# A change to a kernel

A Trainium2 kernel in raw Bass. Each change is traced through the code before it is run; then its result is given, and at the end why.

## The inputs

The reference program's inputs, by name, type and shape:

~~~text
x: float32 [6250, 128]
src: int32 [200000]
dst: int32 [200000]
edge_type_32: int32 [200000]
edge_weight: float32 [200000]
edge_weight1: float32 [200000, 1]
L0_gnn_W1: float32 [128, 256]
L0_gnn_b1: float32 [128]
L0_gnn_W2: float32 [128, 256]
L0_gnn_b2: float32 [128]
L1_gnn_weight: float32 [8, 128, 128]
L1_gnn_w_comp: float32 [32, 8]
L1_gnn_bias_param: float32 [128]
~~~

## The kernel

This version passes the check below. Parts that the changes do not touch are left out, as marked.

~~~python
import numpy as np
import concourse.bass as bass
from concourse import mybir
from contextlib import ExitStack
P = 128
N, E, D = 6250, 200000, 128
RELS, BASES = 32, 8
NBLK = -(-N // P)
NPAD = NBLK * P
NFULL = N // P
NREST = N - NFULL * P
HI = NPAD // P
TBLK = 13
TILES = 1568
# ... lines 15 to 23 left out
BATCH = 16
RING1 = 32
BY_ACT = 8
BY_POOL = 5
ON_DVE = BATCH - BY_POOL
ROW_GROUPS = [range(0, 5), range(5, 11), range(11, 18), range(18, 25)]
BY_SIGN = ROW_GROUPS[2][0]
SPAN = 8
STEP_TILES = 10
UNIT_TILES = 5
PARTS_OF_STEP = [(0, UNIT_TILES), (UNIT_TILES, STEP_TILES)]
HELD_UNITS = 7
HELD = HELD_UNITS * UNIT_TILES
BASIS = BASES * SPAN
REGION = 398
CLASSES = 7
CLASS_BLOCKS = NBLK // CLASSES
CLASS_TILES = 60
PER = 4
ROUNDS_SORTED = CLASS_TILES // PER
# ... lines 44 to 46 left out
WIDE = 42
WIDE_BASIS = BASES * WIDE
STEPS = (TILES - REGION) // STEP_TILES
RING_BLOCKS = 4
RING_NODES = RING_BLOCKS * P
RING_G = RING_NODES + SPAN
RING_S = RING_NODES + WIDE
# ... lines 54 to 59 left out
CHUNKS = []
for first, sizes, bank0 in PASSES:
    at = first
# ... lines 63 to 71 left out
OUT_CHUNKS = [(at, min(OUT_BLOCKS, NBLK - at)) for at in range(0, NBLK, OUT_BLOCKS)]
BLOCK_TILES = E // N
LATEST = 20
EARLIEST = LATEST + 2 * STEP_TILES - 2
NODES_SORTED = REGION * P * N // E
# ... lines 77 to 83 stand in the diff
    return max(AHEAD_S * r - EARLY_S, 0) // P
def group_of(i):
    return i % CLASSES * ROUNDS_SORTED + i // CLASSES
def ended_in(b):
    if b == NBLK - 1:
        return STEPS - 1
    return -(-(BLOCK_TILES * (b + 1) + LATEST - REGION) // STEP_TILES) - 1
EVENTS = [(ended_in(b), "gathered", b) for b in range(FIRST_G, NBLK)]
# ... lines 92 to 98 left out
def consumed(n):
    step, ring, b = EVENTS[n]
    return "kept" if in_both(b) and ring == "gathered" else "joined" if in_both(b) else "rectified"
def reused(n):
    step, ring, b = EVENTS[n]
    return b + RING_BLOCKS <= (NBLK - 1 if ring == "gathered" else LAST_S)
def wraps(n):
    step, ring, b = EVENTS[n]
# ... lines 107 to 109 left out
def events_to(step, what):
    return len([n for n, event in enumerate(EVENTS) if event[0] <= step and what(n)])
CHUNK_DONE = [max(EVENTS[n][0] for n in range(len(EVENTS)) if EVENTS[n][2] // OUT_BLOCKS == c) + 1 for c in range(len(OUT_CHUNKS))]
OUT_ORDER = sorted(range(len(OUT_CHUNKS)), key=lambda c: (CHUNK_DONE[c], c))
OUT_AT = []
for c in OUT_ORDER:
    OUT_AT.append(max(CHUNK_DONE[c], OUT_AT[-1] + 3 if OUT_AT and CHUNK_DONE[c] < STEPS - 2 else CHUNK_DONE[c]))
BLOCK_ORDER = [n for n in range(len(EVENTS)) if consumed(n) != "kept"]
def rectified_through(c):
    return len([n for n in BLOCK_ORDER if n <= max(m for m in BLOCK_ORDER if EVENTS[m][2] // OUT_BLOCKS == c)])
UNITS = []
for step in range(STEPS):
    if step == 0:
        UNITS.append((0, "turn", 0))
    UNITS.append((step, "tile", 0))
    if step < GROUPS:
        UNITS += [(step, "wide", i) for i in range(PER)]
# ... lines 127 to 132 stand in the diff
    return 2 * k + min(k, TYPED)
def scatter_after(t):
    return FIRST_SCATTER + t * 8 // 11
def rows_until(half):
    return sum(PARTS_OF_STEP[n % 2][1] - PARTS_OF_STEP[n % 2][0] for n in range(half % HELD_UNITS, half + 1, HELD_UNITS))
# ... lines 138 to 141 left out
def wraps_to(step, ring):
    return events_to(step, lambda n: EVENTS[n][1] == ring and wraps(n))
# ... lines 144 to 156 left out
RING = 16
# ... lines 158 to 161 left out
def regular(nc, flag, x, src, dst, etype, w, w1, lin1, b1, lin2, b2, Wrel, wcomp, brel, out):
    with ExitStack() as ctx:
        def sb(name, shape, dt=F32):
            return ctx.enter_context(nc.sbuf_tensor(name, shape, dt))
        def sem(name):
            return nc.alloc_semaphore(name=name)
# ... lines 168 to 182 left out
        ident = sb("ident", [P, P])
# ... lines 184 to 246 left out
        G = cut(0, HELD * D).rearrange("p (t c) -> p t c", c=D)
        C = [cut(4480 + j * STEP_TILES * BASIS, STEP_TILES * BASIS).rearrange("p (t b j) -> p t b j", b=BASES, j=SPAN) for j in range(2)]
        SUMS_S = cut(6272, BASES * RING_S).rearrange("p (b n) -> p b n", n=RING_S)
        SUMS_G = XT[:, 0:BASES * RING_G].rearrange("p (b n) -> p b n", n=RING_G)
        C2 = [cut(10880 + j * PER * WIDE_BASIS, PER * WIDE_BASIS).rearrange("p (t b j) -> p t b j", b=BASES, j=WIDE) for j in range(2)]
        HALF_ST2 = CLASS_BLOCKS * PER * P // 2
        ST2 = [h1_flat[:, j * HALF_ST2:(j + 1) * HALF_ST2].bitcast(BF16).rearrange("p (k e) -> p k e", e=PER * P) for j in range(2)]
        GT = [unused[:, j * 512:(j + 1) * 512] for j in range(2)]
        G2 = [cut(17280 + j * PER * D, PER * D).rearrange("p (t c) -> p t c", c=D) for j in range(2)]
        HR2 = [h1_flat[:, 3584 + j * 512:4096 + j * 512] for j in range(2)]
        HY2 = [h1_flat[:, 4608 + j * 512:5120 + j * 512] for j in range(2)]
# ... lines 258 to 263 left out
        PLACE2 = XT[:, 4944:4944 + PER * WIDE].rearrange("p (t j) -> p t j", j=WIDE)
# ... lines 265 to 287 left out
        def bank(b, n=512, off=0):
            return PS[:, b * 512 + off:b * 512 + off + n]
# ... lines 290 to 350 left out
        s_y = sem("residual_added")
# ... lines 352 to 366 left out
        s_coefc = sem("coefficients_copied")
        s_place = sem("places_scaled")
        s_c = sem("matrix_made")
        s_gath = [sem(f"nodes_gathered{j}") for j in range(HELD_UNITS)]
        s_u = sem("basis_sums_made")
        s_turned = sem("sources_turned_copied")
        s_bp = sem("blocks_multiplied")
        s_addg = sem("gathered_sums_added")
        s_adds = sem("sorted_sums_added")
        s_freed = sem("ring_blocks_zeroed")
        s_kept = sem("gathered_parts_kept")
        s_join = sem("parts_joined")
        s_act = sem("messages_rectified")
        s_resid = [sem(f"residual_loaded{j}") for j in range(2)]
        s_ft = sem("messages_transposed")
        s_out = [sem(f"out_stored{j}") for j in range(2)]
        s_sortc = sem("sort_constants_made")
        s_pad = sem("slots_padded")
        s_r4 = sem("region_records_made")
        s_memb = sem("members_marked")
        s_tot = sem("class_totals_made")
        s_totc = sem("class_totals_copied")
# ... lines 389 to 406 left out
        def tiles_of(t, first, parts, n):
            return bass.AP(t.tensor, first, [[P, parts], [1, n]])
        def blocks_of(t, first, n):
            return bass.AP(t.tensor, first, [[P, P], [P * P, 12], [1, n]])
# ... lines 411 to 421 left out
        def messages_of(c):
            if OUT_CHUNKS[c][0] > LAST_S:
                return HR2[c % 2]
            return HR_MIXED if sum(OUT_CHUNKS[c]) > LAST_S + 1 else HR_SORTED
        def ring_block(ring, b):
            at = b % RING_BLOCKS * P
            return (SUMS_G if ring == "gathered" else SUMS_S)[:, :, at:at + P]
# ... lines 429 to 435 stand in the diff
        def _(sp):
            NATDi, NATD2i = NATD.bitcast(I32), NATD2.bitcast(I32)
            def natural(to, t, loaded):
                sp.dma_start(to[:, 0:12, :], blocks_of(t, 0, P)).then_inc(loaded, 16)
# ... lines 440 to 493 left out
            def types_spread(s):
# ... lines 495 to 501 left out
                if s < GROUPS:
                    first = group_of(s) * PER * P
                    for c in range(PER):
                        sp.dma_start(ETB2[s % 2][c * RELS:(c + 1) * RELS, :], bass.AP(srel_d.tensor, first + c * P, [[0, RELS], [1, P]])).then_inc(s_etb2[s % 2], 16)
# ... lines 506 to 516 left out
            def stored(m):
                at, nb = OUT_CHUNKS[OUT_ORDER[m]]
                sp.wait_ge(s_ln, len(CHUNKS) + m + 1)
                if at + nb <= NFULL:
                    sp.dma_start(rows(out, at, nb), HY2[m % 2][:, 0:nb * P].rearrange("p (b c) -> p b c", c=D)).then_inc(s_out[m % 2], 16)
                else:
                    sp.dma_start(out[NFULL * P:N, :], HY2[m % 2][0:NREST, 0:D]).then_inc(s_out[m % 2], 16)
# ... lines 524 to 531 left out
            def residual_loaded(m):
                at, nb = OUT_CHUNKS[OUT_ORDER[m]]
# ... lines 534 to 539 left out
                sp.dma_start(in_blocks(HY2[m % 2], nb), rows(x1_d, at, nb)).then_inc(s_resid[m % 2], 16)
            kept = loaded = 0
            for s in range(2, STEPS):
                while OUT_AT[kept] + 6 <= s:
                    stored(kept)
                    kept += 1
                while loaded < len(OUT_ORDER) and OUT_AT[loaded] <= s and loaded < kept + 2:
# ... lines 547 to 559 left out
        def _(pool):
# ... lines 561 to 567 left out
            nc.gpsimd.memset(ident[:], 1.0).then_inc(s_ident, 1)
# ... lines 569 to 631 left out
            kept = 0
# ... lines 633 to 652 left out
            for t in range(REGION, TILES):
                step, j = divmod(t - REGION, STEP_TILES)
                n, i = 2 * step + j // UNIT_TILES, j % UNIT_TILES
                if i == 0 and n >= HELD_UNITS:
                    half = n - HELD_UNITS
                    pool.wait_ge(s_u, UNIT[half // 2, "tile", half % 2] + 1)
                pool.indirect_dma_start(G[:, n % HELD_UNITS * UNIT_TILES + i, :], None, x1_d,
                                        bass.IndirectOffsetOnAxis(ap=SRC[:, t:t + 1], axis=0)).then_inc(s_gath[n % HELD_UNITS], 16)
        @block.scalar
        def _(act):
            act.wait_ge(s_heads, TBLK)
            for b in range(4):
                n = min(512, TBLK * P - b * 512)
                nc.scalar.activation(HEADS[:, b * 512:b * 512 + n], bank(b, n), ACT.Copy).then_inc(s_headc, 1)
            act.wait_ge(s_natw, 48)
            nc.scalar.activation(REC_of[:, 2, :], NATW.rearrange("p k c -> p (k c)"), ACT.Copy).then_inc(s_recw, 1)
# ... lines 669 to 677 left out
            for area in (NATS, NATE[:, 0:TYPED, :]):
                nc.scalar.activation(area, area.bitcast(I32), ACT.Copy).then_inc(s_natf, 1)
            act.wait_ge(s_wt, 1)
            nc.scalar.activation(WT_sb[:].rearrange("p a b -> p (a b)"), bank(7), ACT.Copy).then_inc(s_wtc, 1)
            def copied(k):
                n = windows_in(k)
                act.wait_ge(s_kt, k + 1)
                for j, t in enumerate((K1T, K2T, WWT)):
                    nc.scalar.activation(t[:, k * P:k * P + n], bank(6 + k % 2, n, j * P), ACT.Copy).then_inc(s_ktc, 1)
            def tiles(k):
                n = min(P, TILES - k * P)
                act.wait_ge(s_nt, k + 1)
                for j, t in ((0, SRC), (2, ET), (3, NORM)):
# ... lines 691 to 693 left out
                    nc.scalar.activation(t[:, k * P:k * P + m], bank(5, m, j * P), ACT.Copy).then_inc(s_ntc, 1)
            def weighted(n, q):
                if q == 0:
                    act.wait_ge(s_hot, n + 1)
                for i in (range(0, 4), range(4, BY_ACT))[q]:
                    v, r = n * BATCH + i, n % 2 * BATCH + i
                    nc.scalar.activation(S1[:, r, :], S1[:, r, :], ACT.Copy, scale=WWT[:, v:v + 1]).then_inc(s_wa, 1)
# ... lines 701 to 703 left out
            for k in range(WBLK):
                if k + 1 < WBLK:
                    copied(k + 1)
                for i in range(windows_in(k) // GROUP):
# ... lines 708 to 714 left out
                    nc.scalar.activation(ST[0:M1, n % 3, q * GROUP * P:(q + 1) * GROUP * P],
                                         PS[0:M1, q * GROUP * P:(q + 1) * GROUP * P], ACT.Copy).then_inc(s_ev, 1)
                    if i == 4 and k < TBLK:
                        tiles(k)
            def x_copied(c):
                n = min(4, NBLK - 4 * c) * P
                act.wait_ge(s_xt, c + 1)
                nc.scalar.activation(XT[:, c * 512:c * 512 + n], bank(7, n), ACT.Copy).then_inc(s_xtc, 1)
            for a, t in enumerate((SRC, LOC, ET, NORM)):
# ... lines 724 to 728 left out
                nc.scalar.activation(R4[:, :, a], t[:, 0:REGION], ACT.Copy).then_inc(s_r4, 1)
# ... lines 730 to 732 left out
            for h in PARTS:
                n = min(P, REGION - h * P)
                nc.scalar.activation(TOTALS[0:n, :, h], bank(7, CLASSES, 256 + h * CLASSES)[0:n, :], ACT.Copy).then_inc(s_totc, 1)
            for c, (at, nb, b) in enumerate(CHUNKS):
# ... lines 737 to 742 left out
                nc.scalar.activation(H1[:, at:at + nb, :].rearrange("p a b -> p (a b)"), bank(b, n), ACT.Copy).then_inc(s_h1, 1)
            def sorted_copied():
                act.wait_ge(s_tab2, 1)
                n = GROUPS * PER
                for t, at in ((LOC2, bank(7, n)), (NORM2, bank(0, n))):
                    nc.scalar.activation(t, at.rearrange("p (c q) -> p q c", c=PER), ACT.Copy).then_inc(s_sortcp, 1)
# ... lines 749 to 766 left out
            def applied(c):
# ... lines 768 to 770 left out
                for j in range(nb):
                    made = made_in(c)[:, j * P:(j + 1) * P]
                    last = nc.scalar.activation(made, made, ACT.Identity, scale=st[:, h, 4, j:j + 1], bias=st[:, h, 5, j:j + 1])
                last.then_inc(s_ln, 1)
            def halved(c):
                at, nb, b = CHUNKS[c]
                act.wait_ge(s_ln, c + 1)
                nc.scalar.activation(XS[:, at:at + nb, 0, :], in_blocks(made_in(c), nb), ACT.Copy).then_inc(s_high, 1)
                act.wait_ge(s_left, c + 1)
                nc.scalar.activation(XS[:, at:at + nb, 1, :], in_blocks(left_in(c), nb), ACT.Copy).then_inc(s_mid, 1)
# ... lines 781 to 801 left out
            def coefficients_copied(s):
# ... lines 803 to 807 left out
                nc.scalar.activation(COEF[s % 2][:, 0:n], bank(7, n), ACT.Copy).then_inc(s_coefc, 1)
            def sources_copied(i):
                act.wait_ge(s_gs, i + 1)
                if i >= 2:
                    act.wait_ge(s_u, UNIT[i - 2, "turn", 0] + 1)
                nc.scalar.activation(GT[i % 2], bank(2), ACT.Copy).then_inc(s_gc, 1)
            def turned_copied(i):
                n = UNIT[i, "turn", 0]
# ... lines 816 to 822 stand in the diff
                if consumed(n) == "kept":
                    nc.scalar.activation(kept_part(b), product_at(), ACT.Copy).then_inc(s_kept, 1)
                else:
                    c = b // OUT_BLOCKS
                    earlier = [o for o in range(len(OUT_CHUNKS)) if o < c and messages_of(o) is messages_of(c)]
                    if earlier:
                        act.wait_ge(s_ft, OUT_ORDER.index(earlier[-1]) + 1)
                    to = messages_of(c)[:, b % OUT_BLOCKS * P:(b % OUT_BLOCKS + 1) * P]
                    if consumed(n) == "joined":
                        act.wait_ge(s_join, b - FIRST_G + 1)
                        nc.scalar.activation(to, kept_part(b), ACT.Relu, bias=bcol[:, 1:2]).then_inc(s_act, 1)
                    else:
                        nc.scalar.activation(to, product_at(), ACT.Relu, bias=bcol[:, 1:2]).then_inc(s_act, 1)
                if reused(n):
                    width = P + (SPAN if ring == "gathered" else WIDE) * wraps(n)
                    at = b % RING_BLOCKS * P
                    sums = (SUMS_G if ring == "gathered" else SUMS_S)[:, :, at:at + width]
                    nc.scalar.activation(sums, zero[:, 0:1].unsqueeze(2).to_broadcast([P, BASES, width]), ACT.Copy).then_inc(s_freed, 1)
            def rooted(m):
                at, nb = OUT_CHUNKS[OUT_ORDER[m]]
# ... lines 843 to 851 left out
            for s in range(OUT_AT[-1] + 3):
# ... lines 853 to 856 left out
                for m in range(len(OUT_ORDER)):
                    if OUT_AT[m] == s - 1:
# ... lines 859 to 861 left out
                if s + 2 < STEPS:
# ... lines 863 to 866 left out
        def _(pe):
# ... lines 868 to 873 left out
            nc.tensor.matmul(bank(4, P), ident[:], iota[:], start=True, stop=True).then_inc(s_num, 1)
            pe.wait_ge(s_small, N_SMALL)
            for j in range(4):
                last = nc.tensor.transpose(bank(7, P, j * P), wtmp[:, j, :], ident[:])
# ... lines 878 to 880 left out
            def keys_transposed(k):
# ... lines 882 to 884 left out
                for j, a in enumerate((KEY[:, k % 2, :], GR[:, k % 3, 1, :], GR[:, k % 3, 2, :])):
                    last = nc.tensor.transpose(bank(6 + k % 2, P, j * P), a, ident[:])
                last.then_inc(s_kt, 1)
            def tiles_transposed(k):
# ... lines 889 to 891 left out
                for j, t in enumerate((NATS[:, k, :], NATD[:, k, 0:P], NATE[:, k, :], NATN[:, k, :])):
                    if j == 2 and k >= TYPED:
                        continue
                    last = nc.tensor.transpose(bank(5, P, j * P), t, ident[:])
# ... lines 896 to 922 left out
            def x_transposed(c):
# ... lines 924 to 929 left out
                for j in range(min(4, NBLK - 4 * c)):
                    last = nc.tensor.transpose(bank(7, P, j * P), X[:, 4 * c + j, :], ident[:])
# ... lines 932 to 942 left out
            def linear(l, c):
# ... lines 944 to 947 left out
                if l:
# ... lines 949 to 954 left out
                    elif to == 7 and c:
# ... lines 956 to 958 left out
            def turned(l, c):
# ... lines 960 to 964 left out
                for j in range(nb):
                    last = nc.tensor.transpose(bank(b, P, j * P), HR[c % 2][:, j * P:(j + 1) * P] if l else XT[:, cols(at + j, 1)], ident[:])
# ... lines 967 to 986 left out
            def sorted_transposed():
                pe.wait_ge(s_locn, 1)
                pe.wait_ge(s_sorted, 16)
                pe.wait_ge(s_y, PASS_CHUNKS[3][0])
                few = ident[0:GROUPS, 0:GROUPS]
# ... lines 992 to 996 left out
            for l in range(2):
                for p, (at, sizes, bank0) in enumerate(PASSES):
                    before = (l, p - 1) if p else (l - 1, 3)
                    for k in range(NBLK):
                        n = (l * 4 + p) * NBLK + k
                        pe.wait_ge(s_ld[n % 4], 16 * (n // 4 + 1))
                        if k == 0 and l * 4 + p >= 2:
# ... lines 1004 to 1006 left out
                            else:
                                pe.wait_ge(s_y, done - len(CHUNKS))
# ... lines 1009 to 1026 left out
                        if before[0] >= 0:
                            todo = list(PASS_CHUNKS[before[1]])
                            if before[0] == 0 and k % 4 == 1 and k // 4 < len(todo):
                                weight_sums(todo[k // 4])
                            if k % 4 == 0 and 1 <= k // 4 <= len(todo):
                                linear(before[0], todo[k // 4 - 1])
                            if k % 4 == 3 and 1 <= k // 4 <= len(todo):
                                turned(before[0], todo[k // 4 - 1])
            final = list(PASS_CHUNKS[3])
            linear(1, final[0])
            for c in final:
                if c + 1 in final:
                    linear(1, c + 1)
                turned(1, c)
            def coefficients(s):
# ... lines 1042 to 1047 stand in the diff
                for q in range(-(-STEP_TILES // 4)):
                    k = min(4, STEP_TILES - 4 * q)
                    last = nc.tensor.matmul(bank(7, k * BASES, q * 4 * BASES), RELT[s % 2][0:k * RELS, q * P:(q + 1) * P],
                                            wcd[0:k * RELS, 0:k, :].rearrange("p a b -> p (a b)"), start=True, stop=True)
                last.then_inc(s_coef, 1)
            def sources(i, part):
# ... lines 1054 to 1057 left out
                first = group_of(i) // ROUNDS_SORTED * CLASS_BLOCKS
                begin, end = SOURCE_PARTS[part]
                pe.wait_ge(s_low, CHUNK_OF[first + end - 1] + 1)
                for j in range(begin, end):
                    for a, rows_part in enumerate((XS[:, first + j, 0, :], XS[:, first + j, 1, :], LOW[:, first + j, :])):
                        last = nc.tensor.matmul(bank(2), rows_part, ST2[i % 2][:, j, :],
                                                start=(j == 0 and a == 0), stop=(j == CLASS_BLOCKS - 1 and a == 2))
# ... lines 1065 to 1078 stand in the diff
                half = 2 * s + i
                pe.wait_ge(s_c, half + 1)
# ... lines 1081 to 1087 stand in the diff
                n = UNIT[i, "turn", 0]
# ... lines 1089 to 1113 stand in the diff
            def result_transposed(m):
# ... lines 1115 to 1123 stand in the diff
            coefficients(0)
            coefficients(1)
            for i in range(2):
                for part in range(len(SOURCE_PARTS)):
                    sources(i, part)
# ... lines 1129 to 1131 left out
            for s in range(OUT_AT[-1] + 1):
                if s < STEPS:
# ... lines 1134 to 1146 left out
                if s < STEPS:
# ... lines 1148 to 1150 left out
                if s + 2 < STEPS:
# ... lines 1152 to 1154 left out
                for m in range(len(OUT_ORDER)):
                    if OUT_AT[m] == s:
                        result_transposed(m)
        @block.vector
        def _(dve):
# ... lines 1160 to 1171 left out
            for k in range(TBLK):
                nc.vector.tensor_scalar(DIAG[:, k, :], ident[:], hc[:, k:k + 1], None, ALU.mult).then_inc(s_diag, 1)
# ... lines 1174 to 1184 left out
            link(nc.vector.tensor_copy(ident_h[:], ident[:]))
# ... lines 1186 to 1207 left out
            def violations():
# ... lines 1209 to 1214 left out
                link(nc.vector.tensor_scalar(JUNK[:, 0:2 * TBLK], JUNK[:, 0:2 * TBLK], float(SPAN), None, ALU.is_ge))
                link(nc.vector.scalar_tensor_tensor(JUNK[:, 0:TBLK], NATD[:, :, P - 1], float(N), JUNK[:, 0:TBLK], ALU.is_lt, ALU.mult))
                link(nc.vector.tensor_reduce(bad[:, 2:3], JUNK[:, 0:2 * TBLK], AX, ALU.add))
                for col, later, first, end, extra in ((3, LATEST, FIRST_G, NBLK - 1, 0), (4, EARLIEST, FIRST_G, NBLK - RING_BLOCKS, (RING_BLOCKS - 1) * P - SPAN)):
                    n, at = end - first, BLOCK_TILES * (first + 1) + later
                    heads = HEADS[:, at:at + BLOCK_TILES * (n - 1) + 1:BLOCK_TILES]
                    ends = JUNK[:, 256:256 + n]
                    link(nc.vector.tensor_scalar(ends, iota[:, 0:n], float(P), float(P * (first + 1) + extra), ALU.mult, ALU.add))
# ... lines 1223 to 1242 left out
            def batch(n):
                if n >= 2:
                    dve.wait_ge(s_bmm, (n - 1) * BATCH // GROUP)
                first = n % 2 * BATCH
                part, whole, rest = slice(first, first + ON_DVE), slice(first, first + BATCH), slice(first + BY_ACT, first + ON_DVE)
# ... lines 1248 to 1353 left out
            def stats(h, nb, count, to, by_act=False):
# ... lines 1355 to 1364 left out
                for j in range(nb):
                    made = to[:, j * P:(j + 1) * P]
                    link(nc.vector.tensor_scalar(made, made, mv[:, h, j, 0:1], st[:, h, 4, j:j + 1], ALU.subtract, ALU.mult))
                dve.sem_inc(s_ln, 1)
            def finished(c):
# ... lines 1370 to 1378 left out
                dve.sem_inc(s_y, 1)
# ... lines 1380 to 1425 left out
            def relations(s):
# ... lines 1427 to 1431 left out
                dve.wait_ge(s_etb[s % 2], 64 * (s // 2 + 1) + (16 if s == STEPS - 1 else 0))
# ... lines 1433 to 1435 left out
            def matrix(s):
                if s:
                    dve.wait_ge(s_c, 2 * s)
                link(nc.vector.tensor_tensor(PLACE, numbers(STEP_TILES, SPAN), spread(of_step(LOC, s), STEP_TILES, SPAN), ALU.is_equal))
                nc.vector.tensor_tensor(PLACE, PLACE, spread(of_step(NORM, s), STEP_TILES, SPAN), ALU.mult).then_inc(s_place, 1)
                dve.wait_ge(s_place, s + 1)
                dve.wait_ge(s_coefc, s + 1)
                coef = COEF[s % 2][:, 0:STEP_TILES * BASES].rearrange("p (t b) -> p t b", b=BASES)
                if s >= 2:
                    dve.wait_ge(s_u, UNIT[s - 2, "tile", 1] + 1)
                for first, end in PARTS_OF_STEP:
                    ks, n = slice(first, end), end - first
                    nc.vector.tensor_tensor(C[s % 2][:, ks, :, :], coef[:, ks, :].unsqueeze(3).to_broadcast([P, n, BASES, SPAN]),
                                            PLACE[:, ks, :].unsqueeze(2).to_broadcast([P, n, BASES, SPAN]), ALU.mult).then_inc(s_c, 1)
            def wide_matrix(i):
# ... lines 1451 to 1453 left out
                link(nc.vector.tensor_tensor(PLACE2, numbers(PER, WIDE), spread(LOC2[:, q, :], PER, WIDE), ALU.is_equal))
                link(nc.vector.tensor_tensor(PLACE2, PLACE2, spread(NORM2[:, q, :], PER, WIDE), ALU.mult))
                if i >= 2:
                    dve.wait_ge(s_u, UNIT[i - 2, "wide", PER - 1] + 1)
                dve.wait_ge(s_coefc, i + 1)
                coef = COEF[i % 2][:, STEP_TILES * BASES:(STEP_TILES + PER) * BASES].rearrange("p (t b) -> p t b", b=BASES)
                nc.vector.tensor_tensor(C2[i % 2], coef.unsqueeze(3).to_broadcast([P, PER, BASES, WIDE]),
                                        PLACE2.unsqueeze(2).to_broadcast([P, PER, BASES, WIDE]), ALU.mult).then_inc(s_c2, 1)
# ... lines 1462 to 1472 left out
            def tile_heads(s, i):
                first, end = PARTS_OF_STEP[i]
                return heads_loaded(table[0:1, REGION + s * STEP_TILES + first:REGION + s * STEP_TILES + end])
            def tile_added(s, i, j, base):
                n = UNIT[s, "tile", i]
                if j == 0:
                    dve.wait_ge(s_u, n + 1)
                count = added_tiles(s, i) - PARTS_OF_STEP[i][1] + PARTS_OF_STEP[i][0] + j
# ... lines 1481 to 1487 stand in the diff
                count = added_wide(i, c) - 1
# ... lines 1489 to 1495 stand in the diff
                step, ring, b = EVENTS[n]
                before = [m for m in events_in(step) if m < n and EVENTS[m][1] == ring and wraps(m)]
                if ring == "gathered":
                    dve.wait_ge(s_addg, added_after(step - 1, ring) + STEP_TILES + len(before))
                    nc.vector.tensor_tensor(SUMS_G[:, :, 0:SPAN], SUMS_G[:, :, 0:SPAN], SUMS_G[:, :, RING_NODES:RING_G], ALU.add).then_inc(s_addg, 1)
                else:
                    dve.wait_ge(s_adds, added_after(step - 1, ring) + PER + len(before))
                    nc.vector.tensor_tensor(SUMS_S[:, :, 0:WIDE], SUMS_S[:, :, 0:WIDE], SUMS_S[:, :, RING_NODES:RING_S], ALU.add).then_inc(s_adds, 1)
            def joined(n):
                step, ring, b = EVENTS[n]
                dve.wait_ge(s_bp, n + 1)
                dve.wait_ge(s_kept, b - FIRST_G + 1)
                nc.vector.tensor_tensor(kept_part(b), kept_part(b), product_at(), ALU.add).then_inc(s_join, 1)
            def summed(m):
                at, nb = OUT_CHUNKS[OUT_ORDER[m]]
# ... lines 1511 to 1517 stand in the diff
                for j in range(nb):
                    link(nc.vector.bn_aggr(mv[:, h, j, :], bn[:, h, j, :]))
                dve.sem_inc(s_var, 1)
            def normalized(m):
                at, nb = OUT_CHUNKS[OUT_ORDER[m]]
# ... lines 1523 to 1525 left out
                for j in range(nb):
                    made = HY2[h][:, j * P:(j + 1) * P]
                    link(nc.vector.tensor_scalar(made, made, mv[:, h, j, 0:1], st[:, h, 4, j:j + 1], ALU.subtract, ALU.mult))
# ... lines 1529 to 1532 left out
            relations(1)
            sources(0)
            matrix(0)
            wide_matrix(0)
            sources(1)
# ... lines 1538 to 1544 stand in the diff
                if s < STEPS:
                    for j, base in enumerate(first):
# ... lines 1547 to 1554 stand in the diff
                if s < GROUPS:
                    wide_added(s, 0, wide[0])
                    wide_added(s, 1, wide[1])
                if s + 1 < GROUPS:
                    wide_matrix(s + 1)
                for n in events_in(s - 1):
                    if consumed(n) == "joined":
                        joined(n)
                for m in range(len(OUT_ORDER)):
                    if OUT_AT[m] == s - 2:
                        normalized(m)
                if s < STEPS:
                    freed = events_to(s - 1, reused)
                    if freed:
                        dve.wait_ge(s_freed, freed)
                    if s < GROUPS:
                        wide_added(s, 2, wide[2])
                        wide_added(s, 3, wide[3])
                    for j, base in enumerate(rest):
                        tile_added(s, 1, j, base)
                for n in events_in(s):
                    if wraps(n):
                        wrapped(n)
# ... lines 1578 to 1584 stand in the diff
    return -(-n // m) * m
def due(count):
    return not (isinstance(count, int) and count == 0)
def rounds(eng, n, step):
# ... lines 1589 to 1601 left out
class Sort:
    def __init__(self, shift, lanes):
        self.shift, self.window = shift, 1 << shift
        self.bins = NPAD >> shift
        self.wide = self.bins + 1
        self.lanes = lanes
        self.cells = lanes * self.wide
# ... lines 1609 to 1619 left out
def general(nc, flag, x, src, dst, etype, w, w1, lin1, b1, lin2, b2, Wrel, wcomp, brel, out):
    with ExitStack() as ctx:
        def sb(name, shape, dt=F32):
            return ctx.enter_context(nc.sbuf_tensor("general_" + name, shape, dt))
        def sem(name):
            return ctx.enter_context(nc.semaphore("general_" + name))
# ... lines 1626 to 1639 left out
        G = sb("G", [P, RING, D + 1])
        sel = sb("sel", [P, RING, P])
        ident = sb("ident", [P, P])
# ... lines 1643 to 1651 left out
        gflat = G[:].rearrange("p t c -> p (t c)")
# ... lines 1653 to 1702 left out
        def bank(b, n=512, off=0):
            return PS[:, b * 512 + off:b * 512 + off + n]
# ... lines 1705 to 1771 left out
        def _(sp):
            with irregular(sp):
# ... lines 1774 to 1796 left out
                sp.dma_start(S[0][:, 0:RING, :], by_tile[:, 0:RING, :]).then_inc(srt[0]["first"], 16)
# ... lines 1798 to 1875 left out
        def _(act):
            with irregular(act):
# ... lines 1878 to 1887 left out
                def fill(s):
                    d = srt[s]
                    def step(i):
                        for h in range(2):
                            if due(i * (HALF * 16)):
                                act.wait_ge(d["scat"][h], i * (HALF * 16))
                            for wd, a in enumerate(words[s]):
                                to = (rringf if wd else rring)[:, h * HALF:(h + 1) * HALF, wd]
                                nc.scalar.activation(to, a[:, bass.ds(i * RING + h * HALF, HALF)], ACT.Copy).then_inc(d["rec"], 1)
# ... lines 1897 to 1906 left out
                nc.scalar.activation(WT_sb[:].rearrange("p a b -> p (a b)"), bank(7), ACT.Copy).then_inc(s_wtc, 1)
                for l in range(2):
                    d = lay[l]
                    if l == 0:
                        act.wait_ge(srt[0]["first"], 16)
# ... lines 1912 to 1915 left out
                    def step(i, own):
                        for q in range(4):
# ... lines 1918 to 1921 left out
                            nc.scalar.activation(idx[:, ks], S[0][:, frm, 0], ACT.Copy).then_inc(d["idx"][q], 1)
                            if due(i * QUART + T0[l]):
                                act.wait_ge(d["sel"][q], i * QUART + T0[l])
                            nc.scalar.activation(rringf[:, ks, 1:3], Sf[0][:, frm, 1:3], ACT.Copy).then_inc(d["rec"][q], 1)
                        if own:
                            if due(i):
                                act.wait_ge(d["ownT"], i)
                            nc.scalar.activation(own_st.rearrange("p (b c) -> p b c", c=D), (X, H1)[l][:, bass.ds(i * SEPT, SEPT), :], ACT.Copy).then_inc(d["ownst"], 1)
# ... lines 1930 to 1935 left out
                    def transposed(i):
# ... lines 1937 to 1939 left out
                        nc.scalar.activation(meanT, trs(), ACT.Copy).then_inc(d["trc"], 1)
# ... lines 1941 to 1965 left out
                def records(i):
                    nc.scalar.activation(rringf[:, :, 1:4], Sf[1][:, bass.ds(i * RING, RING), 1:4], ACT.Copy).then_inc(d["rec"][0], 1)
                def indices(i, q):
                    nc.scalar.activation(idx[:, q * QUART:(q + 1) * QUART], S[1][:, bass.ds(i * RING + q * QUART, QUART), 0], ACT.Copy).then_inc(d["idx"][q], 1)
                def relations(i):
                    act.wait_ge(d["relT"], i + 1)
                    nc.scalar.activation(relT.rearrange("p a b -> p (a b)"), bank(0), ACT.Copy).then_inc(d["relTc"], 1)
                def step(i, ahead):
# ... lines 1974 to 1976 left out
                    for q in range(4):
# ... lines 1978 to 1984 left out
                        for k in range(0, QUART, 2):
                            t = q * QUART + k
                            act.wait_ge(d["mm"][q], i * QUART + (T0[2] + k + 2))
                            nc.scalar.activation(Ub[:, :, t:t + 2, :].rearrange("p b t j -> p t b j"),
                                                 basis_sums(t, 2).rearrange("p (t b j) -> p t b j", t=2, j=DWIN), ACT.Copy).then_inc(d["uc"][q], 1)
# ... lines 1990 to 2007 left out
        def _(pe):
            with irregular(pe):
# ... lines 2010 to 2075 left out
                for l in range(2):
                    d = lay[l]
                    def step(i, own):
                        for q in range(4):
# ... lines 2080 to 2085 left out
                            for t in range(q * QUART, (q + 1) * QUART):
                                nc.tensor.matmul(sums(t), sel[:, t, :], G[:, t, :], start=True, stop=True).then_inc(d["mm"][q], 1)
# ... lines 2088 to 2142 left out
                def step(i, before, ahead):
                    for q in range(4):
# ... lines 2145 to 2149 left out
                        elif before is not None:
                            pe.wait_ge(d["uc"][q + 2], before * 2 + 2)
# ... lines 2152 to 2173 left out
        def _(dve):
            with irregular(dve):
# ... lines 2176 to 2216 left out
                def starts(s):
                    st, d, L = SORTS[s], srt[s], SORTS[s].lanes
                    tiles, incl, ones_r, first = (tot[:, j, 0:st.bins] for j in range(4))
# ... lines 2220 to 2358 left out
                nc.vector.memset(G[:, :, D:D + 1], 1.0).then_inc(s_rows, 1)
# ... lines 2360 to 2396 left out
                                nc.vector.tensor_tensor(a, a, sums(t), ALU.add).then_inc(d["add"][q], 1)
# ... lines 2398 to 2478 left out
                        nc.vector.tensor_tensor(a, a, bank(6 + t // HALF, DWIN, t % HALF * DWIN), ALU.add).then_inc(d["add"][q], 1)
# ... lines 2480 to 2490 left out
                def joined(i):
# ... lines 2492 to 2529 left out
~~~

## The check

Each version is built for the chip and then run in the instruction-level simulator with its race detector on. The run must end, and the outputs must be finite and agree with the reference within bounds. A version can fail by a data race, a semaphore race, a deadlock, NaN or inf, wrong values, a read of memory that it has not written, or a refusal by the build. The simulator fills memory that was never written with NaN and refuses most reads of bytes that still belong to an earlier tile.

## Change 1, to the kernel above

~~~diff
--- before.py
+++ after.py
@@ -77,7 +77,8 @@
 FIRST_G = (NODES_SORTED - 64) // P
 LAST_S = (NODES_SORTED + 64) // P
 AHEAD_S, EARLY_S = 112, 116
-UNIT_BANKS = [0, 1, 5, 6]
+UNIT_BANKS = [0, 1, 3, 4, 5, 6]
+RING_BANKS = len(UNIT_BANKS)
 KEPT_CHUNK = 10
 SOURCE_PARTS = [(0, 3), (3, 5), (5, CLASS_BLOCKS)]
 def sorted_begun(r):
@@ -127,6 +128,8 @@
     UNITS.append((step, "tile", 1))
     if step + 1 < GROUPS:
         UNITS.append((step + 1, "turn", 0))
+    UNITS += [(step, "result", m) for m in range(len(OUT_AT)) if OUT_AT[m] == step]
+UNITS += [(step, "result", m) for step in range(STEPS, OUT_AT[-1] + 1) for m in range(len(OUT_AT)) if OUT_AT[m] == step]
 UNIT = {u: n for n, u in enumerate(UNITS)}
 TYPED = -(-REGION // P)
 def copies_to(k):
@@ -429,7 +432,7 @@
         def kept_part(b):
             return KEPT[:, (b - FIRST_G) * P:(b - FIRST_G + 1) * P]
         def product_at():
-            return bank(4, P)
+            return bank(7, P, 256)
         def in_blocks(t, nb):
             return t[:, 0:nb * P].rearrange("p (k c) -> p k c", c=D)
         @block.sync
@@ -816,7 +819,7 @@
                 act.wait_ge(s_u, n + 1)
                 if i >= 2:
                     act.wait_ge(s_u, UNIT[i - 2, "wide", PER - 1] + 1)
-                nc.scalar.activation(G2[i % 2].rearrange("p t c -> p (t c)"), bank(UNIT_BANKS[n % 4]), ACT.Copy).then_inc(s_turned, 1)
+                nc.scalar.activation(G2[i % 2].rearrange("p t c -> p (t c)"), bank(UNIT_BANKS[n % RING_BANKS]), ACT.Copy).then_inc(s_turned, 1)
             def block_taken(n):
                 step, ring, b = EVENTS[n]
                 act.wait_ge(s_bp, n + 1)
@@ -1042,6 +1045,9 @@
                 pe.wait_ge(s_rel, marked_to(s))
                 if s:
                     pe.wait_ge(s_coefc, s)
+                before = events_to(s - 3, lambda n: True)
+                if before:
+                    product_taken(before - 1)
                 if s < GROUPS:
                     nc.tensor.matmul(bank(7, PER * BASES, STEP_TILES * BASES), RELT2[s % 2],
                                      wcd[0:PER * RELS, 0:PER, :].rearrange("p a b -> p (a b)"), start=True, stop=True)
@@ -1065,14 +1071,16 @@
                 if end == CLASS_BLOCKS:
                     last.then_inc(s_gs, 1)
             def unit_bank_free(n):
-                if n >= 4:
-                    step, kind, i = UNITS[n - 4]
+                if n >= RING_BANKS:
+                    step, kind, i = UNITS[n - RING_BANKS]
                     if kind == "tile":
                         pe.wait_ge(s_addg, added_tiles(step, i))
                     elif kind == "wide":
                         pe.wait_ge(s_adds, added_wide(step, i))
+                    elif kind == "turn":
+                        pe.wait_ge(s_turned, step + 1)
                     else:
-                        pe.wait_ge(s_turned, step + 1)
+                        pe.wait_ge(s_y, len(CHUNKS) + i + 1)
             def tiles_summed(s, i):
                 n = UNIT[s, "tile", i]
                 unit_bank_free(n)
@@ -1081,7 +1089,7 @@
                 pe.wait_ge(s_gath[half % HELD_UNITS], 16 * rows_until(half))
                 first, end = PARTS_OF_STEP[i]
                 for j in range(end - first):
-                    last = nc.tensor.matmul(bank(UNIT_BANKS[n % 4], BASIS, j * BASIS), G[:, half % HELD_UNITS * UNIT_TILES + j, :],
+                    last = nc.tensor.matmul(bank(UNIT_BANKS[n % RING_BANKS], BASIS, j * BASIS), G[:, half % HELD_UNITS * UNIT_TILES + j, :],
                                             C[s % 2][:, first + j, :, :].rearrange("p b j -> p (b j)"), start=True, stop=True)
                 last.then_inc(s_u, 1)
             def sources_turned(i):
@@ -1089,25 +1097,28 @@
                 unit_bank_free(n)
                 pe.wait_ge(s_gc, i + 1)
                 for c in range(PER):
-                    last = nc.tensor.transpose(bank(UNIT_BANKS[n % 4], P, c * P), GT[i % 2][:, c * P:(c + 1) * P], ident[:])
+                    last = nc.tensor.transpose(bank(UNIT_BANKS[n % RING_BANKS], P, c * P), GT[i % 2][:, c * P:(c + 1) * P], ident[:])
                 last.then_inc(s_u, 1)
             def wide_summed(i, c):
                 n = UNIT[i, "wide", c]
                 unit_bank_free(n)
                 pe.wait_ge(s_turned, i + 1)
                 pe.wait_ge(s_c2, i + 1)
-                nc.tensor.matmul(bank(UNIT_BANKS[n % 4], WIDE_BASIS), G2[i % 2][:, c, :], C2[i % 2][:, c, :, :].rearrange("p b j -> p (b j)"),
+                nc.tensor.matmul(bank(UNIT_BANKS[n % RING_BANKS], WIDE_BASIS), G2[i % 2][:, c, :], C2[i % 2][:, c, :, :].rearrange("p b j -> p (b j)"),
                                  start=True, stop=True).then_inc(s_u, 1)
+            def product_taken(n):
+                if consumed(n) == "kept":
+                    pe.wait_ge(s_kept, len([m for m in range(n + 1) if consumed(m) == "kept"]))
+                elif consumed(n) == "joined":
+                    pe.wait_ge(s_join, len([m for m in range(n + 1) if consumed(m) == "joined"]))
+                else:
+                    pe.wait_ge(s_act, len([m for m in range(n + 1) if consumed(m) != "kept"]))
             def block_multiplied(n):
                 step, ring, b = EVENTS[n]
                 pe.wait_ge(s_addg if ring == "gathered" else s_adds, added_after(step, ring))
+                pe.wait_ge(s_coefc, min(step + 3, STEPS))
                 if n:
-                    if consumed(n - 1) == "kept":
-                        pe.wait_ge(s_kept, len([m for m in range(n) if consumed(m) == "kept"]))
-                    elif consumed(n - 1) == "joined":
-                        pe.wait_ge(s_join, len([m for m in range(n) if consumed(m) == "joined"]))
-                    else:
-                        pe.wait_ge(s_act, len([m for m in range(n) if consumed(m) != "kept"]))
+                    product_taken(n - 1)
                 for a in range(BASES):
                     last = nc.tensor.matmul(product_at(), Wr[:, a, :], ring_block(ring, b)[:, a, :], start=(a == 0), stop=(a == BASES - 1))
                 last.then_inc(s_bp, 1)
@@ -1115,9 +1126,10 @@
                 c = OUT_ORDER[m]
                 at, nb = OUT_CHUNKS[c]
                 pe.wait_ge(s_act, rectified_through(c))
-                pe.wait_ge(s_y, len(CHUNKS) + m)
+                n = UNIT[OUT_AT[m], "result", m]
+                unit_bank_free(n)
                 for j in range(nb):
-                    last = nc.tensor.transpose(bank(3, P, j * P), messages_of(c)[:, j * P:(j + 1) * P], ident[:])
+                    last = nc.tensor.transpose(bank(UNIT_BANKS[n % RING_BANKS], P, j * P), messages_of(c)[:, j * P:(j + 1) * P], ident[:])
                 last.then_inc(s_ft, 1)
             pe.wait_ge(s_relu, len(CHUNKS))
             pe.wait_ge(s_y, len(CHUNKS))
@@ -1481,7 +1493,7 @@
                 if count:
                     dve.wait_ge(s_addg, count)
                 a = SUMS_G[:, :, bass.ds(base, SPAN)]
-                nc.vector.tensor_tensor(a, a, bank(UNIT_BANKS[n % 4], BASIS, j * BASIS).rearrange("p (b j) -> p b j", j=SPAN), ALU.add).then_inc(s_addg, 1)
+                nc.vector.tensor_tensor(a, a, bank(UNIT_BANKS[n % RING_BANKS], BASIS, j * BASIS).rearrange("p (b j) -> p b j", j=SPAN), ALU.add).then_inc(s_addg, 1)
             def wide_added(i, c, base):
                 n = UNIT[i, "wide", c]
                 dve.wait_ge(s_u, n + 1)
@@ -1489,7 +1501,7 @@
                 if count:
                     dve.wait_ge(s_adds, count)
                 a = SUMS_S[:, :, bass.ds(base, WIDE)]
-                nc.vector.tensor_tensor(a, a, bank(UNIT_BANKS[n % 4], WIDE_BASIS).rearrange("p (b j) -> p b j", j=WIDE), ALU.add).then_inc(s_adds, 1)
+                nc.vector.tensor_tensor(a, a, bank(UNIT_BANKS[n % RING_BANKS], WIDE_BASIS).rearrange("p (b j) -> p b j", j=WIDE), ALU.add).then_inc(s_adds, 1)
             def wide_heads(s):
                 return heads_loaded(TABLE2[:, PER * group_of(s):PER * (group_of(s) + 1)]) if s < GROUPS else []
             def wrapped(n):
@@ -1511,7 +1523,8 @@
                 n, h = nb * P, m % 2
                 dve.wait_ge(s_ft, m + 1)
                 dve.wait_ge(s_resid[h], 16 * (m // 2 + 1))
-                nc.vector.tensor_tensor(HY2[h][:, 0:n], bank(3, n), HY2[h][:, 0:n], ALU.add).then_inc(s_y, 1)
+                made = bank(UNIT_BANKS[UNIT[OUT_AT[m], "result", m] % RING_BANKS], n)
+                nc.vector.tensor_tensor(HY2[h][:, 0:n], made, HY2[h][:, 0:n], ALU.add).then_inc(s_y, 1)
                 dve.wait_ge(s_y, len(CHUNKS) + m + 1)
                 for j in range(nb):
                     link(nc.vector.bn_stats(bn[:, h, j, :], HY2[h][:, j * P:(j + 1) * P]))
@@ -1538,7 +1551,7 @@
             relations(2)
             sources(2)
             dve.wait_ge(s_zero, 2)
-            first = tile_heads(0, 0)
+            first, wide, rest = tile_heads(0, 0), wide_heads(0), tile_heads(0, 1)
             for s in range(OUT_AT[-1] + 3):
                 if KEPT_CHUNK + s < len(CHUNKS):
                     split(KEPT_CHUNK + s)
@@ -1547,8 +1560,6 @@
                         tile_added(s, 0, j, base)
                 if s + 1 < STEPS:
                     matrix(s + 1)
-                if s < STEPS:
-                    wide, rest = wide_heads(s), tile_heads(s, 1)
                 for m in range(len(OUT_ORDER)):
                     if OUT_AT[m] == s - 1:
                         summed(m)
@@ -1578,7 +1589,7 @@
                 if s + 3 < GROUPS:
                     sources(s + 3)
                 if s + 1 < STEPS:
-                    first = tile_heads(s + 1, 0)
+                    first, wide, rest = tile_heads(s + 1, 0), wide_heads(s + 1), tile_heads(s + 1, 1)
                 if s + 3 < STEPS:
                     relations(s + 3)
 def up(n, m):
~~~

### Trace

1. Hunks in order.
 - Constants: `UNIT_BANKS` grows from [0, 1, 5, 6] to [0, 1, 3, 4, 5, 6], with `RING_BANKS` = 6.
 - `UNITS`: gains ("result", m) entries at step `OUT_AT[m]`, so every later `UNIT` number shifts.
 - `product_at()`: moves from bank 4 to bank 7, columns 256 to 383.
 - `turned_copied`: bank index modulo 6.
 - `coefficients(s)`: new `product_taken(before - 1)` on s_kept, s_join or s_act.
 - `unit_bank_free`: distance 6, plus a result case on s_y.
 - `tiles_summed`, `sources_turned`, `wide_summed`: modulo 6.
 - `block_multiplied`: new s_coefc wait; the old consumption waits become `product_taken`.
 - `result_transposed`: ring bank in place of bank 3, and `unit_bank_free` in place of the s_y wait.
 - `tile_added`, `wide_added`, `summed`: read the new ring banks.
 - DVE head loads: `wide` and `rest` are loaded together with `first`, one iteration earlier.

2. Bank 7 columns. Coefficients for tiles fill 10 * 8 = 80 columns, and the sorted part starts at 80 and fills 4 * 8 = 32, ending at 112. The product takes 256 to 383. The bytes are disjoint, but the bank is shared, and the Trainium skill's PSUM page makes two engines on one bank and quadrant an error even at disjoint columns. Can a PE write of coefficients meet a read of the product? `coefficients(s)` waits for the last event of step s-3 to be taken. `block_multiplied` for a step waits `s_coefc >= min(step + 3, STEPS)`, so coefficients through step+2 are already copied out. With products of step s-1 multiplied in iteration s ahead of `coefficients(s + 2)`, each side waits for the other's reader. The call to `block_multiplied` is in left-out lines, so that placement is not printed; the two new offsets agree with it.

3. Accumulation in bank 7. The PSUM page says a first matmul clears written bits over the whole bank and the quadrants it writes. The product's eight matmuls run a = 0 to 7 in one loop with no other matmul between them. Each coefficients matmul has `start=True, stop=True`, so it accumulates nothing. No open group is cut.

4. `product_taken` counts. For n kept, s_kept must reach the kept events through n. For joined, `s_join` rises once per joined event. Otherwise s_act counts all non-kept events, and ACT raises it once for both joined and rectified events. The expressions match the removed ones with n-1 put for n. Closed.

5. Banks 3 and 4 at the start of the ring. Units 2 and 3 take them with no free wait, since n < 6. Before the loop PE does `pe.wait_ge(s_relu, len(CHUNKS))` and `pe.wait_ge(s_y, len(CHUNKS))`, so the readers counted by those two semaphores have finished. The older users of these banks are partly left out.

6. The result's free wait. `summed(m)` reads the result bank and raises s_y; DVE then waits `len(CHUNKS) + m + 1`. `unit_bank_free` waits `len(CHUNKS) + i + 1` with i = m for a result unit. The number is the one raised by the read of that bank, so the reuse is ordered.

7. What is a `UNIT` number used for besides the bank? It is also a semaphore value.
 - `tile_added`: `n = UNIT[s, "tile", i]`, then `dve.wait_ge(s_u, n + 1)`.
 - `wide_added`: the same.
 - `turned_copied`: `n = UNIT[i, "turn", 0]`, then `act.wait_ge(s_u, n + 1)`.
 - Pool: waits `UNIT[half // 2, "tile", half % 2] + 1`.
 So s_u has to rise once for every entry of `UNITS`. Who raises it? `tiles_summed`, `sources_turned` and `wide_summed` each end in `then_inc(s_u, 1)`. `result_transposed` ends in `last.then_inc(s_ft, 1)` only.

8. Could a left-out line raise s_u for the result? The whole body of `result_transposed` is in the hunk, from its def to `last.then_inc(s_ft, 1)`. Its call is printed too: `if OUT_AT[m] == s: result_transposed(m)`, the last statement of the PE loop, followed by `@block.vector`. In the passing code the three kinds in `UNITS` were the three that raise s_u. The unchanged left-out lines would already have broken that equality had they held another increment. After k results, s_u lags the numbering by k.

9. Are there results before the last step? STEPS = (1568 - 398) / 10 = 117 and NBLK = 49. A chunk holds at most four blocks, because its messages are transposed into one 512-column bank. The sorted ring serves the early blocks: NODES_SORTED = 398 * 128 * 6250 // 200000 = 1592, so FIRST_G = 1528 // 128 = 11 and LAST_S = 1656 // 128 = 12. Blocks 0 to 10 have no gathered event. The sorted frontier moves 112 nodes per round (`max(AHEAD_S * r - EARLY_S, 0) // P`), so 512 nodes pass by about round 6 and 1024 by about round 11. `OUT_AT` has several entries far below 116.

10. Lag 1, after the first result. Take turn(s+1) at number n. PE raises s_u to n for it, while ACT needs n + 1. The next PE unit is tile (s+1, 0), which raises s_u to n + 1, provided its own bank is free. ACT may then proceed, one unit late. This lag alone need not stop the ring.

11. Lag 2, after the second result. Turn(s+1) has number n and brings s_u to n - 1; tile (s+1, 0) brings it to n. ACT's `turned_copied(s+1)` waits for n + 1. The next increment must come from `wide_summed(s+1, 0)`, but that first does `pe.wait_ge(s_turned, i + 1)` with i = s+1. That s_turned increment is attached to ACT's copy, which is itself waiting on s_u. PE waits for ACT and ACT for PE: a cycle with no other source of increments. It is met while s+1 < GROUPS, where wide units are issued. The value of GROUPS is not printed, but `CLASSES * ROUNDS_SORTED` = 105 is the span of `group_of`, beyond round 11.

12. Independent check without GROUPS. The last tile unit needs s_u to reach `UNIT[116, "tile", 1] + 1`, which counts every result of steps 0 to 115. Even if PE issued all its units, s_u would end short by the number of results, less any units issued later. After tile (116, 1) there is no turn or tile left to make it up. DVE's `tile_added(116, 1, ...)` therefore cannot pass on any schedule.

13. Does the lag release anything early first? Too high a threshold makes each wait later, never earlier, so no buffer is reused too soon. The PE free waits use s_addg, s_adds, s_turned and s_y, whose values do not depend on `UNIT`. No race follows from the shift.

14. Head loads. `first`, `wide` and `rest` now hold 5 + 4 + 5 = 14 values together. `heads_loaded` is left out, so the registers they take cannot be counted. `wide_heads(0)` moves before the loop, where `wide_matrix(0)` and `dve.wait_ge(s_zero, 2)` precede it; the wait for TABLE2 lies in left-out lines. Nothing printed shows a fault.

15. Ranking. The certain fault is the result units counted in `UNIT` but never added to s_u. It is met near the second result, when ACT's turned copy and PE's wide matmul wait on each other, and at the latest at the final tiles. The bank 7 sharing and the head loads show no printed fault. The forecast is a deadlock.

Verdict before the run: it deadlocks (chance of passing: 3 in 100).

### Result

The version deadlocked.

~~~text
DeadlockException: Deadlock detected!
simulate(): machine quiescent with 5 timeline(s) still parked — deadlock:
  Core 0: PE waits for ACT, ACT waits for PE.
  The program has branches, so an instruction said to be still to come may never run.
  Core 0: PE is stuck at I-24522 (EventSemaphore, just before kernel.py:1107): sources_turned_copied (Sem201) is 41 and must be >= 42. ACT I-13443 (Activation, kernel.py:822) would add 1, but comes 1 instruction after I-13442, where ACT is stuck; 63 more instructions would add to it.
  Core 0: ACT is stuck at I-13442 (EventSemaphore, just before kernel.py:822): basis_sums_made (Sem200) is 289 and must be >= 290. PE I-24523 (Matmult, kernel.py:1107) would add 1, but comes 1 instruction after I-24522, where PE is stuck; 469 more instructions would add to it.
  Core 0: PL is stuck at I-7413 (RegisterMove, just before kernel.py:662): basis_sums_made (Sem200) is 289 and must be >= 291. PE I-24523 (Matmult, kernel.py:1107) would add 1, but comes 1 instruction after I-24522, where PE is stuck; 469 more instructions would add to it.
  Core 0: DVE is stuck at I-39173 (EventSemaphore, just before kernel.py:1496): basis_sums_made (Sem200) is 289 and must be >= 291. PE I-24523 (Matmult, kernel.py:1107) would add 1, but comes 1 instruction after I-24522, where PE is stuck; 469 more instructions would add to it.
  ... the rest is left out
~~~

## Trying a fix

Steps 7, 8 and 11 found it. `turned_copied(41)` has unit number 289, two results included, so ACT wants `s_u` at 290. PE stands at 289 in `wide_summed(41, 0)`, wanting `s_turned` at 42. Each result must raise `s_u` once, after its transposes finish.

~~~diff
--- before.py
+++ after.py
@@ -1132,4 +1132,6 @@
                     last = nc.tensor.transpose(bank(UNIT_BANKS[n % RING_BANKS], P, j * P), messages_of(c)[:, j * P:(j + 1) * P], ident[:])
                 last.then_inc(s_ft, 1)
+                pe.wait_ge(s_ft, m + 1)
+                pe.sem_inc(s_u, 1)
             pe.wait_ge(s_relu, len(CHUNKS))
             pe.wait_ge(s_y, len(CHUNKS))
~~~

Every entry of `UNITS` now raises `s_u` once, in list order, since results end the PE loop body. PE's new wait is met by its own transposes, so it adds no cycle, and it places the increment after all earlier ones. `sem_inc` already stands beside `then_inc` for `s_y`. The risk is a later fault in bank 7 or the result banks that the deadlock hid; the printed waits look sufficient, so passing is likely. Chance of passing: 83 in 100.

The patched version passed the check.

The run confirms that one increment of `s_u` per result ends the deadlock; the patched version was not run on a chip. It cures the fault and keeps the whole change. PE now stops at `pe.wait_ge(s_ft, m + 1)` until its own transposes finish. The last transpose could perhaps raise `s_u` itself, with the `s_ft` waiters moved to `s_u` and unit numbers. The bank 7 and head-load hunks were not tested alone.

## Why change 1 failed

A count that readers await as list position plus one holds only if each entry of the list raises the semaphore once, in list order. The rule comes from the code. Before the change `UNITS` held only turn, tile and wide entries, the kinds that raise s_u.

A chip would hang too (not run): the waits are unsatisfiable in the instruction streams, which the Trainium skill's page on debugging hangs names as a cause.

The trace in hindsight. Steps 7 and 8 decided it and hold; step 11 gave the cycle that the message shows.

Step 9 argued early results from the sorted frontier, whose rounds take seven steps each. The gathered ring supplies them sooner: by `ended_in`, blocks 19 and 23 end in steps 26 and 38. With four-block chunks, which is inferred because `OUT_BLOCKS` is not printed, the first two results likely fall at steps 27 and 39.

Steps 2 and 14 rested on left-out lines. The patched version keeps the bank 7 sharing and the head loads and passes, so neither fails in the simulator; that settles nothing about the chip.

To carry over. When a new kind of entry joins a list whose index serves both as ring position and as semaphore threshold, check that each new entry raises that same semaphore exactly once, in list order and after its work is done.
